# A change to a kernel

A Trainium2 kernel in raw Bass for eight cores. Each change is traced through the code before it is run; then its result is given, and at the end why.

## The inputs

From the reference program:

~~~python
kernel_name = 'mk_prb_d1_jaxref_1024_a4d800'
def setup_inputs(seed: int = 0):
    np.random.seed(seed)
    _w = jnp.asarray
    def _L0_attn_setup():
        import jax, jax.numpy as jnp
        import numpy as np
        B, S, H = (2, 8192, 1024)
        NUM_HEADS = 16
        HEAD_DIM = H // NUM_HEADS
        KERNEL = 7
        DILATION = 1
        SCALE = 1.0 / np.sqrt(HEAD_DIM)
        key = jax.random.key(seed)
        ks = jax.random.split(key, 9)
        init = 0.02
        return {'hidden_states': jax.random.normal(ks[0], (B, S, H), dtype=jnp.float32), 'w_q': jax.random.normal(ks[1], (H, H), dtype=jnp.float32) * init, 'b_q': jnp.zeros((H,), dtype=jnp.float32), 'w_k': jax.random.normal(ks[2], (H, H), dtype=jnp.float32) * init, 'b_k': jnp.zeros((H,), dtype=jnp.float32), 'w_v': jax.random.normal(ks[3], (H, H), dtype=jnp.float32) * init, 'b_v': jnp.zeros((H,), dtype=jnp.float32), 'w_o': jax.random.normal(ks[4], (H, H), dtype=jnp.float32) * init, 'b_o': jnp.zeros((H,), dtype=jnp.float32)}
    _L0_attn_in = _L0_attn_setup()
    def _L0_ffn_setup():
        import jax, jax.numpy as jnp
        import numpy as np
        EPS = 1e-05
        @jax.custom_vjp
        def ste_quantize(w):
            scale = jnp.maximum(jnp.mean(jnp.abs(w)), EPS)
            return jnp.clip(jnp.round(w / scale), -1.0, 1.0)
        def _ste_fwd(w):
            return (ste_quantize(w), None)
        def _ste_bwd(_, g):
            return (g,)
        ste_quantize.defvjp(_ste_fwd, _ste_bwd)
        key = jax.random.key(seed)
        k1, k2 = jax.random.split(key)
        x = jax.random.normal(k1, (8, 8192, 1024), dtype=jnp.float32)
        weight = jax.random.normal(k2, (1024, 1024), dtype=jnp.float32) * 0.02
        return {'x': x, 'weight': weight}
    _L0_ffn_in = _L0_ffn_setup()
    _d = {
        "L0_attn_hidden_states": _L0_attn_in["hidden_states"],
        "L0_attn_w_q": _L0_attn_in["w_q"],
        "L0_attn_b_q": _L0_attn_in["b_q"],
        "L0_attn_w_k": _L0_attn_in["w_k"],
        "L0_attn_b_k": _L0_attn_in["b_k"],
        "L0_attn_w_v": _L0_attn_in["w_v"],
        "L0_attn_b_v": _L0_attn_in["b_v"],
        "L0_attn_w_o": _L0_attn_in["w_o"],
        "L0_attn_b_o": _L0_attn_in["b_o"],
        "L0_ffn_weight": _L0_ffn_in["weight"],
    }
    _x0 = _d["L0_attn_hidden_states"]
    _d["L0_attn_hidden_states"] = jax.random.normal(jax.random.fold_in(jax.random.key(seed), 1), (2, 16384, 1024), dtype=_x0.dtype)
    del _x0
    return _d
~~~

## The kernel

This version passes the check below.

~~~python
import contextlib
import ml_dtypes
import numpy as np
import concourse.bass as bass
import concourse.mybir as mybir
from concourse.bass_utils import run_bass_kernel_spmd
F32 = mybir.dt.float32
BF16 = mybir.dt.bfloat16
AF = mybir.ActivationFunctionType
ALU = mybir.AluOpType
AX = mybir.AxisListType
H = 1024
NC = 8
OWN = 4096
BQ = 58
BK = 64
TQ = 2 * BQ
KW = 128
NW = 36
NBLK = 71
BW = 4
NB = 9
NT = OWN // 128
NXT = 33
ROWS = 128 * NXT
RING = 1536
XW = 2048
AR = 384
NEG = -1.0e30
TQB = BW * TQ
KB = TQB + 6
ROW = 64 + BQ
def n_q(b):
    return min(TQB, OWN - TQB * b)
def n_blk(w):
    return min(2, NBLK - 2 * w)
def n_k(b):
    return BQ * (min(2 * BW, NBLK - 2 * BW * b) - 1) + BK
def last_tile(b):
    return (TQB * b + n_k(b) - 1) // 128
def last_window(t):
    return (128 * t + 127) // TQ
def out_step(t):
    return last_window(t) + 1
def out_tile(s):
    return next((t for t in range(NT) if out_step(t) == s), None)
def qk_of(s):
    b, j = divmod(s + 6, BW)
    return (b, 2 * j) if 2 <= b < NB else None
def tile_steps():
    at = {}
    for i in range(NXT - 1, 7, -1):
        b = next(b for b in range(NB) if last_tile(b) >= i)
        at[i] = min(BW * b - 7, at.get(i + 1, NW) - 1)
    at[8], at[9] = 0, 1
    return at
TILE_STEP = tile_steps()
def x_tiles(s):
    return [i for i in range(8, NXT) if TILE_STEP[i] == s]
def xend():
    reads = [(TQB * b, n_k(b)) for b in range(NB)] + [(TQB * b + 3, n_q(b)) for b in range(NB)]
    reads += [(BQ * j, BK) for j in range(NBLK)] + [(128 * t + 3, 128) for t in range(NT)]
    return max(u % RING + n for u, n in reads)
XEND = xend()
def build_program():
    nc = bass.Bass("TRN2", target_bir_lowering=False)
    x_h = nc.dram_tensor("x", [ROWS, H], F32, kind="ExternalInput").ap()
    w_h = {n: nc.dram_tensor(n, [H, H], F32, kind="ExternalInput").ap() for n in ("wq", "wk", "wo", "wft")}
    w_h["wv"] = nc.dram_tensor("wv", [256, 4 * H], F32, kind="ExternalInput").ap()
    bias_h = nc.dram_tensor("bias", [128, 24], F32, kind="ExternalInput").ap()
    bo_h = nc.dram_tensor("bo", [128, H], F32, kind="ExternalInput").ap()
    id_h = nc.dram_tensor("idm", [128, 128], BF16, kind="ExternalInput").ap()
    mk_h = nc.dram_tensor("mk", [128, 3 * BK], F32, kind="ExternalInput").ap()
    out_h = nc.dram_tensor("out", [OWN, H], F32, kind="ExternalOutput").ap()
    NR = 2
    with contextlib.ExitStack() as st:
        def sb(name, cols, dt):
            return st.enter_context(nc.sbuf_tensor(name, [128, cols], dt))
        def ps(name, cols):
            return st.enter_context(nc.psum_tensor(name, [128, cols], F32))
        def sem(name):
            return st.enter_context(nc.semaphore("s_" + name))
        w_b = {n: sb(n + "_b", 8 * H, BF16) for n in ("wq", "wk", "wv", "wo", "wft")}
        xnt = sb("xnt", 8 * XW, BF16)
        qt = [sb(f"qt{k}", 8 * TQB, BF16) for k in range(2)]
        kt = [sb(f"kt{k}", 8 * KB, BF16) for k in range(2)]
        v_sb = [sb(f"v{k}", H, BF16) for k in range(2)]
        x_sb = [sb(f"x{k}", H, F32) for k in range(3)]
        xn = [sb(f"xn{k}", H, BF16) for k in range(2)]
        sm = [sb(f"sm{k}", H, F32) for k in range(2)]
        en = [sb(f"en{k}", H, BF16) for k in range(2)]
        et = [sb(f"et{k}", H, BF16) for k in range(2)]
        att = sb("att", 8 * AR, BF16)
        xr = [sb(f"xr{k}", H, F32) for k in range(NR)]
        brow = sb("brow", H, F32)
        neg = [sb(f"neg{k}", H, BF16) for k in range(2)]
        idm = sb("idm_sb", 128, BF16)
        mk = sb("mk_sb", 3 * BK, F32)
        bias = sb("bias_sb", 24, F32)
        bq8 = sb("bq8", 8, F32)
        ones = sb("ones", 128, F32)
        cst = sb("cst", 2, F32)
        bst = [sb(f"bst{k}", 12, F32) for k in range(2)]
        mv = [sb(f"mv{k}", 4, F32) for k in range(2)]
        nmx = [sb(f"nmx{k}", 16, F32) for k in range(2)]
        den = [sb(f"den{k}", 16, F32) for k in range(2)]
        rec = [sb(f"rec{k}", 16, F32) for k in range(2)]
        wab = sb("wab", 16, F32)
        p_p, p_s, p_a, p_t = ps("p_p", 1536), ps("p_s", 1024), ps("p_a", 1024), ps("p_t", 512)
        t_bank = [p_t[:, :].bitcast(BF16), p_a[:, 0:512].bitcast(BF16)]
        xnt_c = xnt[:, :].rearrange("p (c n) -> p c n", c=8, n=XW)
        wf32 = ([att[:, 0:2 * H].bitcast(F32).rearrange("p (a n) -> p a n", a=2, n=512)]
                + [xnt_c[:, 2 * k:2 * k + 2, 1024:2048].bitcast(F32) for k in range(4)]
                + [brow[:, :].rearrange("p (a n) -> p a n", a=2, n=512)]
                + [xr[k][:, :].rearrange("p (a n) -> p a n", a=2, n=512) for k in range(2)])
        x_mem = [x_sb[0], x_sb[1], x_sb[2], sm[0], sm[1]]
        x_slot = [i if i < 5 else i - 5 if i < 8 else (i - 8) % 3 for i in range(NXT)]
        x_use = [sum(x_slot[j] == x_slot[i] for j in range(i + 1)) for i in range(NXT)]
        x_prev = [max((j for j in range(i) if x_slot[j] == x_slot[i]), default=None) for i in range(NXT)]
        s_x = [sem(f"x{k}") for k in range(5)]
        s_xr = [sem(f"xr{k}") for k in range(NR)]
        s_st = [sem(f"st{k}") for k in range(NR)]
        s_wq = [sem(f"wq{c}") for c in range(8)]
        s_wk = [sem(f"wk{c}") for c in range(8)]
        s_wv = [sem(f"wv{c}") for c in range(4)]
        s_wo = [sem(f"wo{c}") for c in range(4)]
        s_wf = [sem(f"wf{k}") for k in range(8)]
        s_idm, s_bias, s_mk, s_bo = sem("idm"), sem("bias"), sem("mk"), sem("bo")
        s_cst, s_bq8, s_zero = sem("cst"), sem("bq8"), sem("zero")
        s_stat, s_mv, s_ln, s_rstd, s_xn = sem("stat"), sem("mv"), sem("ln"), sem("rstd"), sem("xn")
        s_txn, s_xnt = sem("txn"), sem("xnt")
        s_qj, s_kj, s_vj = sem("qj"), sem("kj"), sem("vj")
        s_qe, s_ke, s_ve, s_ka = sem("qe"), sem("ke"), sem("ve"), sem("ka")
        s_s, s_add, s_nmx, s_exp, s_rec, s_en = (sem("s"), sem("add"), sem("nmx"), sem("exp"),
                                                 sem("rec"), sem("en"))
        s_te, s_et, s_av, s_att, s_o, s_out, s_xrb = (sem("te"), sem("et"), sem("av"), sem("att"), sem("o"),
                                                      sem("out"), sem("xrb"))
        s_wad, s_wsum, s_wtot, s_wsc, s_wthr = (sem("wad"), sem("wsum"), sem("wtot"),
                                                sem("wsc"), sem("wthr"))
        s_wdn, s_tern, s_last = sem("wdn"), sem("tern"), sem("last")
        block = st.enter_context(nc.Block())
        def xcols(k, u, n):
            return xnt[:, k * XW + u % RING:k * XW + u % RING + n]
        def wrapped(i):
            return max(0, min(128, XEND - RING - 128 * (i % 12))) if i >= RING // 128 else 0
        def k_done(b, c):
            return (s_ka, 8 * b + c + 1) if b < 2 else (s_ke, 8 * (b - 2) + c + 1)
        order = [("q", n) for n in range(8)] + [("k", n) for n in range(8)] + [("q", n) for n in range(8, 16)]
        order += [("k", n) for n in range(8, 16)] + [("v", 0), ("v", 1)]
        for s in range(NW + 1):
            if s + 1 < NW:
                order += [("v", 2 * s + 2 + j) for j in range(n_blk(s + 1))]
            n = 8 * qk_of(s)[0] + qk_of(s)[1] if qk_of(s) else None
            if qk_of(s):
                order += [("q", n), ("k", n)]
            if out_tile(s) is not None:
                order.append(("o", 2 * out_tile(s)))
            if qk_of(s):
                order.append(("q", n + 1))
            if out_tile(s) is not None:
                order.append(("o", 2 * out_tile(s) + 1))
            if qk_of(s):
                order.append(("k", n + 1))
        bank_of = {job: 512 * (n % 3) for n, job in enumerate(order)}
        @block.sync
        def _(e):
            def x_load(i):
                if x_prev[i] is not None:
                    e.wait_ge(s_xn, x_prev[i] + 1)
                e.dma_start(x_mem[x_slot[i]][:, :], x_h[128 * i:128 * i + 128, :]).then_inc(s_x[x_slot[i]], 16)
            def xr_load(t):
                if t >= NR:
                    e.wait_ge(s_st[t % NR], 16 * (t // NR))
                e.dma_start(xr[t % NR][:, :], x_h[128 * t + 3:128 * t + 131, :]).then_inc(s_xr[t % NR], 16)
            x_load(0)
            x_load(1)
            e.dma_start(idm[:, :], id_h[:, :]).then_inc(s_idm, 16)
            x_load(2)
            x_load(3)
            e.dma_start(bias[:, :], bias_h[:, :]).then_inc(s_bias, 16)
            e.wait_ge(s_wq[4], 16)
            x_load(4)
            x_load(5)
            e.wait_ge(s_wq[7], 16)
            x_load(6)
            x_load(7)
            e.dma_start(mk[:, :], mk_h[:, :]).then_inc(s_mk, 16)
            e.wait_ge(s_wk[5], 16)
            for k in range(8):
                e.dma_start(wf32[k], w_h["wft"][128 * k:128 * k + 128, :].rearrange(
                    "p (a n) -> p a n", a=2, n=512)).then_inc(s_wf[k], 16)
            e.wait_ge(s_wv[1], 16)
            x_load(8)
            x_load(9)
            x_load(10)
            for s in range(NW):
                t = out_tile(s)
                for i in x_tiles(s):
                    if i + 3 < NXT:
                        x_load(i + 3)
                if s == 0:
                    e.wait_ge(s_tern, 8)
                    e.dma_start(brow[:, :], bo_h[:, :]).then_inc(s_bo, 16)
                    xr_load(0)
                    xr_load(1)
                if t is not None and 1 <= t and t + 1 < NT:
                    xr_load(t + 1)
            for j in range(2):
                e.wait_ge(s_out, 2 * NT - 1 + j)
                e.dma_start(out_h[128 * (NT - 1):, 512 * j:512 * j + 512],
                            xr[(NT - 1) % NR][:, 512 * j:512 * j + 512]).then_inc(s_last, 16)
            for t in range(NT - 1 - NR, NT - 1):
                e.wait_ge(s_st[t % NR], 16 * (t // NR + 1))
            e.wait_ge(s_last, 32)
        @block.gpsimd
        def _(e):
            def store(t):
                e.wait_ge(s_out, 2 * t + 2)
                e.dma_start(out_h[128 * t:128 * t + 128, :], xr[t % NR][:, :]).then_inc(s_st[t % NR], 16)
            def xr_bias(t):
                e.wait_ge(s_xr[t % NR], 16 * (t // NR + 1))
                e.tensor_tensor(xr[t % NR][:, :], xr[t % NR][:, :], brow[:, :], ALU.add).then_inc(s_xrb, 1)
            e.wait_ge(s_x[1], 16)
            for c in range(8):
                e.dma_start(w_b["wq"][:, H * c:H * c + H], w_h["wq"][128 * c:128 * c + 128, :]).then_inc(s_wq[c], 16)
            for c in range(8):
                e.dma_start(w_b["wk"][:, H * c:H * c + H], w_h["wk"][128 * c:128 * c + 128, :]).then_inc(s_wk[c], 16)
            e.wait_ge(s_wf[5], 16)
            for n in range(4):
                j, a = divmod(n, 2)
                e.dma_start(w_b["wv"][:, 4096 * j + 2048 * a:4096 * j + 2048 * a + 2048],
                            w_h["wv"][128 * j:128 * j + 128, 2048 * a:2048 * a + 2048]).then_inc(s_wv[n], 16)
            for n in range(4):
                e.dma_start(w_b["wo"][:, 2 * n * H:2 * n * H + 2 * H].rearrange("p (c n) -> p c n", c=2, n=H),
                            w_h["wo"][256 * n:256 * n + 256, :].rearrange("(c p) n -> p c n", c=2, p=128)
                            ).then_inc(s_wo[n], 16)
            e.wait_ge(s_bo, 16)
            xr_bias(0)
            for t in range(NT - 1):
                xr_bias(t + 1)
                store(t)
        @block.tensor
        def _(e):
            evicted = []
            t_free = [(s_xnt, 0), (s_xnt, 0)]
            def next_bank(job, ev, count):
                n = len(evicted)
                assert order[n] == job
                if n >= 3:
                    e.wait_ge(*evicted[n - 3])
                evicted.append((ev, count))
                return bank_of[job]
            def next_t(m, ev, count):
                if t_free[m][1]:
                    e.wait_ge(*t_free[m])
                t_free[m] = (ev, count)
                return t_bank[m]
            def xn_by_pe(i):
                e.wait_ge(s_xn, i + 1)
                if i == 0:
                    e.wait_ge(s_idm, 16)
                p = next_t(i % 2 if i < 8 else 0, s_xnt, i + 1)
                for c in range(8):
                    op = e.transpose(p[:, KW * c:KW * c + KW], xn[i % 2][:, 128 * c:128 * c + 128], idm[:, :])
                op.then_inc(s_txn, 1)
            def e_by_pe(w):
                e.wait_ge(s_en, w + 1)
                p = next_t(0, s_et, w + 1)
                for c in range(8):
                    op = e.transpose(p[:, KW * c:KW * c + KW], en[w % 2][:, KW * c:KW * c + KW], idm[:, :])
                op.then_inc(s_te, 1)
            def q_job(b, c):
                bank = next_bank(("q", 8 * b + c), s_qe, 8 * b + c + 1)
                if b == 0:
                    e.wait_ge(s_wq[c], 16)
                if c == 0:
                    e.wait_ge(s_xnt, last_tile(b) + 1)
                for k in range(8):
                    op = e.matmul(p_p[:, bank:bank + n_q(b)], w_b["wq"][:, c * H + 128 * k:c * H + 128 * k + 128],
                                  xcols(k, TQB * b + 3, n_q(b)), start=(k == 0), stop=(k == 7))
                op.then_inc(s_qj, 1)
            def k_job(b, c):
                bank = next_bank(("k", 8 * b + c), *k_done(b, c))
                if b == 0:
                    e.wait_ge(s_wk[c], 16)
                for k in range(8):
                    op = e.matmul(p_p[:, bank:bank + n_k(b)], w_b["wk"][:, c * H + 128 * k:c * H + 128 * k + 128],
                                  xcols(k, TQB * b, n_k(b)), start=(k == 0), stop=(k == 7))
                op.then_inc(s_kj, 1)
            def v_job(w, j):
                bank = next_bank(("v", 2 * w + j), s_ve, 2 * w + j + 1)
                if w == 0 and j == 0:
                    for n in range(4):
                        e.wait_ge(s_wv[n], 16)
                for k in range(8):
                    for par in range(2):
                        op = e.matmul(p_p[64 * par:64 * par + 64, bank:bank + 512], xcols(k, TQ * w + BQ * j, BK),
                                      w_b["wv"][:, 4096 * par + 512 * k:4096 * par + 512 * k + 512],
                                      start=(k == 0), stop=(k == 7))
                op.then_inc(s_vj, 1)
            def scores(w):
                b, a = divmod(w, BW)
                if a == 0:
                    e.wait_ge(s_qe, 8 * b + 8)
                    e.wait_ge(*k_done(b, 7))
                if w >= 1:
                    e.wait_ge(s_add, w)
                else:
                    e.wait_ge(s_zero, 1)
                for c in range(8):
                    for j in range(n_blk(w)):
                        for par in range(2):
                            rows = slice(64 * par, 64 * par + 64)
                            at = a * TQ + BQ * j
                            op = e.matmul(p_s[64 * j:64 * j + BQ, 512 * par + BK * c:512 * par + BK * c + BK],
                                          qt[b % 2][rows, c * TQB + at:c * TQB + at + BQ],
                                          kt[b % 2][rows, c * KB + at:c * KB + at + BK],
                                          start=True, stop=True)
                op.then_inc(s_s, 1)
            def att_v(w):
                e.wait_ge(s_et, w + 1)
                e.wait_ge(s_ve, 2 * w + n_blk(w))
                if w >= 1:
                    e.wait_ge(s_att, w)
                else:
                    e.wait_ge(s_xnt, 8)
                    e.wait_ge(s_wsc, 1)
                for c in range(8):
                    for j in range(n_blk(w)):
                        for par in range(2):
                            h = (c + 4 * par) % 8
                            rows = slice(64 * par, 64 * par + 64)
                            at = 512 * (h // 4) + TQ * (h % 4) + BQ * j
                            op = e.matmul(p_a[rows, at:at + BQ],
                                          v_sb[w % 2][rows, 512 * j + 64 * h:512 * j + 64 * h + 64],
                                          et[w % 2][rows, KW * h + 64 * j:KW * h + 64 * j + BQ],
                                          start=True, stop=True)
                op.then_inc(s_av, 1)
            def out_job(t, j):
                bank = next_bank(("o", 2 * t + j), s_out, 2 * t + j + 1)
                if t == 0 and j == 0:
                    e.wait_ge(s_tern, 8)
                for k in range(8):
                    e.matmul(p_p[:, bank:bank + 512], xcols(k, 128 * t + 3, 128),
                             w_b["wft"][:, k * H + 512 * j:k * H + 512 * j + 512], start=(k == 0), stop=False)
                if t == 0 and j == 0:
                    for n in range(4):
                        e.wait_ge(s_wo[n], 16)
                e.wait_ge(s_att, last_window(t) + 1)
                for k in range(8):
                    op = e.matmul(p_p[:, bank:bank + 512],
                                  att[:, k * AR + 128 * t % AR:k * AR + 128 * t % AR + 128],
                                  w_b["wo"][:, k * H + 512 * j:k * H + 512 * j + 512],
                                  start=False, stop=(k == 7))
                op.then_inc(s_o, 1)
            for i in range(4):
                xn_by_pe(i)
            for c in range(8):
                q_job(0, c)
            for c in range(8):
                k_job(0, c)
                if c in (2, 4, 6):
                    xn_by_pe(c // 2 + 3)
            xn_by_pe(7)
            scores(0)
            for c in range(8):
                q_job(1, c)
                if c == 1:
                    scores(1)
            for c in range(8):
                k_job(1, c)
                if c == 1:
                    e.wait_ge(s_wsum, 1)
                    e.matmul(p_a[:, 512:513], ones[:, :], wab[:, 8:9], start=True, stop=True).then_inc(s_wtot, 1)
                if c == 2:
                    scores(2)
                if c == 3:
                    e_by_pe(0)
            e_by_pe(1)
            v_job(0, 0)
            v_job(0, 1)
            for s in range(NW):
                t = out_tile(s)
                att_v(s)
                if 1 <= s and s + 2 < NW:
                    scores(s + 2)
                if s + 1 < NW:
                    for j in range(n_blk(s + 1)):
                        v_job(s + 1, j)
                if qk_of(s):
                    b, c = qk_of(s)
                    q_job(b, c)
                if 1 <= s and s + 1 < NW:
                    e_by_pe(s + 1)
                if qk_of(s):
                    k_job(b, c)
                if t is not None:
                    out_job(t, 0)
                for i in x_tiles(s):
                    xn_by_pe(i)
                if qk_of(s):
                    q_job(b, c + 1)
                if t is not None:
                    out_job(t, 1)
                if qk_of(s):
                    k_job(b, c + 1)
            out_job(NT - 1, 0)
            out_job(NT - 1, 1)
        @block.vector
        def _(e):
            def stats(i):
                xs, bs, m = x_mem[x_slot[i]], bst[i % 2], mv[i % 2]
                e.wait_ge(s_x[x_slot[i]], 16 * x_use[i])
                for k in range(2):
                    op = e.bn_stats(bs[:, 6 * k:6 * k + 6], xs[:, 512 * k:512 * k + 512])
                op.then_inc(s_stat, 1)
                e.wait_ge(s_stat, i + 1)
                if i >= 2:
                    e.wait_ge(s_xn, i - 1)
                e.bn_aggr(m[:, 0:2], bs[:, 0:12]).then_inc(s_mv, 1)
            def normalise(i):
                m = mv[i % 2]
                e.wait_ge(s_rstd, i + 1)
                if i >= 2:
                    e.wait_ge(s_txn, i - 1)
                e.tensor_scalar(xn[i % 2][:, :], x_mem[x_slot[i]][:, :], m[:, 0:1], m[:, 3:4],
                                ALU.subtract, ALU.mult).then_inc(s_xn, 1)
            def k_evict(b, c):
                n = 8 * b + c
                bank = bank_of["k", n]
                e.wait_ge(s_kj, n + 1)
                if c == 0:
                    e.wait_ge(s_s, BW * (b - 1))
                e.tensor_scalar(kt[b % 2][:, c * KB:c * KB + n_k(b)], p_p[:, bank:bank + n_k(b)],
                                bias[:, 8 + c:9 + c], None, ALU.add).then_inc(s_ke, 1)
            def mask_max(w):
                mt = 0 if w == 0 else (2 if w == NW - 1 else 1)
                m = sm[w % 2]
                e.wait_ge(s_s, w + 1)
                if w == 0:
                    e.wait_ge(s_mk, 16)
                    e.wait_ge(s_xn, 5)
                if w >= 2:
                    e.wait_ge(s_en, w - 1)
                e.tensor_tensor(m[0:ROW, :].rearrange("p (h n) -> p h n", h=16, n=BK),
                                p_s[0:ROW, :].rearrange("p (h n) -> p h n", h=16, n=BK),
                                mk[0:ROW, BK * mt:BK * mt + BK][:, None, :].broadcast_to([ROW, 16, BK]),
                                ALU.add).then_inc(s_add, 1)
                e.wait_ge(s_add, w + 1)
                if w >= 2:
                    e.wait_ge(s_exp, w - 1)
                e.tensor_reduce(nmx[w % 2][0:ROW, :], m[0:ROW, :].rearrange("p (h n) -> p h n", h=16, n=BK),
                                AX.X, ALU.max, negate=True).then_inc(s_nmx, 1)
            def weights(w):
                e.wait_ge(s_exp, w + 1)
                e.reciprocal(rec[w % 2][0:ROW, :], den[w % 2][0:ROW, :]).then_inc(s_rec, 1)
                e.wait_ge(s_rec, w + 1)
                if w >= 2:
                    e.wait_ge(s_te, w - 1)
                else:
                    e.wait_ge(s_zero, 1)
                e.tensor_tensor(en[w % 2][0:ROW, :].rearrange("p (c r n) -> p r c n", c=8, r=2, n=BK),
                                sm[w % 2][0:ROW, :].rearrange("p (r c n) -> p r c n", c=8, r=2, n=BK),
                                rec[w % 2][0:ROW, :].rearrange("p (r c) -> p r c", c=8, r=2)[:, :, :, None]
                                .broadcast_to([ROW, 2, 8, BK]),
                                ALU.mult).then_inc(s_en, 1)
            def e_copy(w):
                e.wait_ge(s_te, w + 1)
                if w >= 2:
                    e.wait_ge(s_av, w - 1)
                e.tensor_copy(et[w % 2][:, :], t_bank[0][:, :]).then_inc(s_et, 1)
            def att_evict(w):
                first = TQ * w
                n = min(TQ, OWN - first)
                at = first % AR
                old = (first + n - 1 - AR) // 128
                e.wait_ge(s_av, w + 1)
                if old >= 0:
                    e.wait_ge(s_o, 2 * old + 2)
                to = att[:, :].rearrange("p (r c n) -> p r c n", r=2, c=4, n=AR)
                of = p_a[:, :].rearrange("p (r n) -> p r n", r=2, n=512)[:, :, 0:4 * TQ].rearrange(
                    "p r (c n) -> p r c n", c=4, n=TQ)
                bv = bias[:, 16:24].rearrange("p (r c) -> p r c", r=2, c=4)[:, :, :, None]
                m = min(n, AR - at)
                op = e.tensor_tensor(to[:, :, :, at:at + m], of[:, :, :, 0:m], bv.broadcast_to([128, 2, 4, m]), ALU.add)
                if m < n:
                    op = e.tensor_tensor(to[:, :, :, 0:n - m], of[:, :, :, m:n],
                                         bv.broadcast_to([128, 2, 4, n - m]), ALU.add)
                op.then_inc(s_att, 1)
            def out_half(t, j):
                bank = bank_of["o", 2 * t + j]
                e.wait_ge(s_o, 2 * t + 1 + j)
                e.wait_ge(s_xrb, t + 1)
                e.tensor_tensor(xr[t % NR][:, 512 * j:512 * j + 512], p_p[:, bank:bank + 512],
                                xr[t % NR][:, 512 * j:512 * j + 512], ALU.add).then_inc(s_out, 1)
            def parts(t):
                return t.rearrange("p (a n) -> p a n", a=2, n=512)
            def signs(k):
                up, dn = parts(w_b["wft"][:, k * H:(k + 1) * H]), parts(neg[k % 2][:, :])
                if k >= 2:
                    e.wait_ge(s_tern, k - 1)
                e.tensor_scalar(up, wf32[k], wab[:, 10:11], wab[:, 9:10], ALU.is_gt, ALU.mult)
                e.tensor_scalar(dn, wf32[k], wab[:, 11:12], wab[:, 9:10], ALU.is_lt, ALU.mult).then_inc(s_wdn, 1)
            def ternary(k):
                up, dn = parts(w_b["wft"][:, k * H:(k + 1) * H]), parts(neg[k % 2][:, :])
                e.wait_ge(s_wdn, k + 1)
                e.tensor_tensor(up, up, dn, ALU.subtract).then_inc(s_tern, 1)
            def wf_abs(k):
                e.wait_ge(s_wf[k], 16)
                e.tensor_reduce(wab[:, k:k + 1], wf32[k], AX.XY, ALU.add,
                                apply_absolute_value=True).then_inc(s_wad, 1)
            e.memset(cst[:, 0:1], 1e-5)
            e.memset(cst[:, 1:2], -0.5).then_inc(s_cst, 1)
            e.memset(ones[:, :], 1.0)
            e.memset(en[0][:, :], 0.0)
            e.memset(en[1][:, :], 0.0)
            e.memset(p_s[:, :], 0.0).then_inc(s_zero, 1)
            stats(0)
            stats(1)
            normalise(0)
            stats(2)
            normalise(1)
            stats(3)
            normalise(2)
            normalise(3)
            e.wait_ge(s_bias, 16)
            e.tensor_scalar_mul(bq8[:, :], bias[:, 0:8], 0.125).then_inc(s_bq8, 1)
            for i in range(4, 8):
                stats(i)
                normalise(i)
            mask_max(0)
            wf_abs(0)
            wf_abs(1)
            mask_max(1)
            for k in range(2, 6):
                wf_abs(k)
            weights(0)
            wf_abs(6)
            wf_abs(7)
            e.wait_ge(s_wad, 8)
            e.tensor_reduce(wab[:, 8:9], wab[:, 0:8], AX.X, ALU.add).then_inc(s_wsum, 1)
            e.wait_ge(s_wtot, 1)
            e.tensor_scalar(wab[:, 9:10], p_a[:, 512:513], 1.0 / (H * H), 1e-5, ALU.mult,
                            ALU.max).then_inc(s_wsc, 1)
            e.wait_ge(s_wsc, 1)
            e.tensor_scalar_mul(wab[:, 10:11], wab[:, 9:10], 0.5)
            e.tensor_scalar_mul(wab[:, 11:12], wab[:, 9:10], -0.5).then_inc(s_wthr, 1)
            e.wait_ge(s_wthr, 1)
            signs(0)
            mask_max(2)
            signs(1)
            ternary(0)
            e_copy(0)
            signs(2)
            ternary(1)
            weights(1)
            for k in range(3, 5):
                signs(k)
                ternary(k - 1)
            e_copy(1)
            signs(5)
            ternary(4)
            weights(2)
            for s in range(NW):
                t, x_now = out_tile(s), x_tiles(s)
                att_evict(s)
                if 1 <= s and s + 2 < NW:
                    mask_max(s + 2)
                for i in x_now[:1]:
                    stats(i)
                if 1 <= s and s + 1 < NW:
                    e_copy(s + 1)
                if qk_of(s):
                    b, c = qk_of(s)
                    k_evict(b, c)
                for i in x_now[:1]:
                    normalise(i)
                if s == 0:
                    for k in range(6, 8):
                        signs(k)
                        ternary(k - 1)
                    ternary(7)
                if t is not None:
                    out_half(t, 0)
                for i in x_now[1:]:
                    stats(i)
                    normalise(i)
                if 1 <= s and s + 2 < NW:
                    weights(s + 2)
                if t is not None:
                    out_half(t, 1)
                if qk_of(s):
                    k_evict(b, c + 1)
            out_half(NT - 1, 0)
            out_half(NT - 1, 1)
        @block.scalar
        def _(e):
            def root(i):
                m = mv[i % 2]
                e.wait_ge(s_mv, i + 1)
                e.activation(m[:, 2:3], m[:, 1:2], AF.Ln, bias=cst[:, 0:1]).then_inc(s_ln, 1)
                e.wait_ge(s_ln, i + 1)
                e.activation(m[:, 3:4], m[:, 2:3], AF.Exp, scale=cst[:, 1:2]).then_inc(s_rstd, 1)
            def xnt_copy(i):
                p = t_bank[i % 2 if i < 8 else 0][:, :].rearrange("p (c n) -> p c n", c=8, n=KW)
                at = 128 * (i % 12)
                e.wait_ge(s_txn, i + 1)
                if i == 8:
                    e.wait_ge(s_tern, 5)
                if i >= 12:
                    e.wait_ge(s_o, 2 * (i - 12) + 2)
                op = e.copy(xnt_c[:, :, at:at + 128], p)
                if wrapped(i):
                    op = e.copy(xnt_c[:, :, RING + at:RING + at + wrapped(i)], p[:, :, 0:wrapped(i)])
                op.then_inc(s_xnt, 1)
            def k_evict(b, c):
                n = 8 * b + c
                bank = bank_of["k", n]
                e.wait_ge(s_kj, n + 1)
                e.activation(kt[b][:, c * KB:c * KB + n_k(b)], p_p[:, bank:bank + n_k(b)],
                             AF.Identity, bias=bias[:, 8 + c:9 + c]).then_inc(s_ka, 1)
            def q_evict(b, c):
                n = 8 * b + c
                bank = bank_of["q", n]
                e.wait_ge(s_qj, n + 1)
                if n == 0:
                    e.wait_ge(s_bq8, 1)
                if b >= 2 and c == 0:
                    e.wait_ge(s_s, BW * (b - 1))
                e.activation(qt[b % 2][:, c * TQB:c * TQB + n_q(b)], p_p[:, bank:bank + n_q(b)],
                             AF.Identity, bias=bq8[:, c:c + 1], scale=0.125).then_inc(s_qe, 1)
            def v_evict(w, j):
                n = 2 * w + j
                bank = bank_of["v", n]
                e.wait_ge(s_vj, n + 1)
                if w >= 2:
                    e.wait_ge(s_av, w - 1)
                e.copy(v_sb[w % 2][:, 512 * j:512 * j + 512], p_p[:, bank:bank + 512]).then_inc(s_ve, 1)
            def exps(w, of):
                e.wait_ge(s_nmx, w + 1)
                if w >= 2:
                    e.wait_ge(s_rec, w - 1)
                m = sm[w % 2]
                for h in of:
                    op = e.activation(m[0:ROW, BK * h:BK * h + BK], m[0:ROW, BK * h:BK * h + BK], AF.Exp,
                                      bias=nmx[w % 2][0:ROW, h:h + 1], accum_out=den[w % 2][0:ROW, h:h + 1])
                if 15 in of:
                    op.then_inc(s_exp, 1)
            e.wait_ge(s_cst, 1)
            e.activation(wab[:, 12:13], cst[:, 0:1], AF.Ln)
            e.activation(wab[:, 13:14], cst[:, 0:1], AF.Exp)
            for i in range(4):
                root(i)
                if i >= 1:
                    xnt_copy(i - 1)
            xnt_copy(3)
            for c in range(8):
                q_evict(0, c)
            for c in range(8):
                k_evict(0, c)
                if c in (0, 1, 4, 6):
                    root((4, 5, None, None, 6, None, 7)[c])
                if c in (2, 4, 6):
                    xnt_copy(c // 2 + 3)
            xnt_copy(7)
            parts = [(w, range(h, min(h + 3, 16))) for w in range(3) for h in range(0, 16, 3)]
            for n in range(16):
                if n < 8:
                    q_evict(1, n)
                else:
                    k_evict(1, n - 8)
                exps(*parts[n])
            exps(*parts[16])
            v_evict(0, 0)
            exps(*parts[17])
            v_evict(0, 1)
            for s in range(NW):
                x_now = x_tiles(s)
                if s + 1 < NW:
                    v_evict(s + 1, 0)
                if 1 <= s and s + 2 < NW:
                    exps(s + 2, range(2))
                if s + 1 < NW and n_blk(s + 1) == 2:
                    v_evict(s + 1, 1)
                if 1 <= s and s + 2 < NW:
                    exps(s + 2, range(2, 3))
                if qk_of(s):
                    b, c = qk_of(s)
                    q_evict(b, c)
                for i in x_now[:1]:
                    root(i)
                if 1 <= s and s + 2 < NW:
                    exps(s + 2, range(3, 10))
                for i in x_now[:1]:
                    xnt_copy(i)
                for i in x_now[1:]:
                    root(i)
                    xnt_copy(i)
                if 1 <= s and s + 2 < NW:
                    exps(s + 2, range(10, 13))
                if qk_of(s):
                    q_evict(b, c + 1)
                if 1 <= s and s + 2 < NW:
                    exps(s + 2, range(13, 16))
    return nc
def make_masks(core):
    t = (np.arange(128) % 64)[:, None]
    j = np.arange(BK)[None, :]
    band = (j >= t) & (j <= t + 6)
    m = np.stack([band, band, band])
    half = NC // 2
    if core % half == 0:
        m[0][:64, :3] = False
    if core % half == half - 1:
        m[2][:64, OWN + 3 - TQ * (NW - 1):] = False
    add = np.where(m, np.float32(0.0), np.float32(NEG)).astype(np.float32)
    return np.ascontiguousarray(add.transpose(1, 0, 2).reshape(128, 3 * BK))
def kernel(L0_attn_hidden_states, L0_attn_w_q, L0_attn_b_q, L0_attn_w_k, L0_attn_b_k,
           L0_attn_w_v, L0_attn_b_v, L0_attn_w_o, L0_attn_b_o, L0_ffn_weight):
    x = np.ascontiguousarray(np.asarray(L0_attn_hidden_states, dtype=np.float32).reshape(-1, H))
    n_tok = x.shape[0]
    assert n_tok == NC * OWN
    xp = np.concatenate([np.zeros((3, H), np.float32), x,
                         np.zeros((ROWS - OWN - 3, H), np.float32)], axis=0)
    def by_columns(w):
        w = np.asarray(w, np.float32).reshape(8, 128, 8, 128)
        return np.ascontiguousarray(w.transpose(2, 1, 0, 3).reshape(H, H))
    def by_parity(w):
        w = np.asarray(w, np.float32).reshape(8, 128, 8, 2, 64)
        return np.ascontiguousarray(w.transpose(3, 1, 0, 2, 4).reshape(256, 4 * H))
    def vec(b):
        return np.asarray(b, np.float32).reshape(8, 128).T
    shared = {
        "wq": by_columns(L0_attn_w_q),
        "wk": by_columns(L0_attn_w_k),
        "wv": by_parity(L0_attn_w_v),
        "wo": np.ascontiguousarray(L0_attn_w_o, dtype=np.float32),
        "wft": np.ascontiguousarray(np.asarray(L0_ffn_weight, np.float32).T),
        "bias": np.ascontiguousarray(np.concatenate(
            [vec(L0_attn_b_q), vec(L0_attn_b_k), vec(L0_attn_b_v)], axis=1)),
        "bo": np.ascontiguousarray(np.broadcast_to(
            np.asarray(L0_attn_b_o, np.float32).reshape(1, H), (128, H))),
    }
    nc = build_program()
    in_maps = []
    for c in range(NC):
        in_maps.append({**shared, "idm": np.eye(128).astype(ml_dtypes.bfloat16), "x": np.ascontiguousarray(xp[c * OWN:c * OWN + ROWS]),
                        "mk": make_masks(c)})
    res = run_bass_kernel_spmd(nc, in_maps, core_ids=list(range(NC)))
    out = np.concatenate([r["out"] for r in res.results], axis=0)
    return out.reshape(2, n_tok // 2, H).astype(np.float32)
~~~

## The check

Each version is built for the chip and then run in the instruction-level simulator with its race detector on. The run must end, and the outputs must be finite and agree with the reference within bounds. A version can fail by a data race, a semaphore race, a deadlock, NaN or inf, wrong values, a read of memory that it has not written, or a refusal by the build. The simulator fills memory that was never written with NaN and refuses most reads of bytes that still belong to an earlier tile.

## Change 1, to the kernel above

~~~diff
--- before.py
+++ after.py
@@ -310,11 +310,13 @@
                 for c in range(8):
                     for j in range(n_blk(w)):
                         for par in range(2):
+                            h = (c + 4 * par) % 8
                             rows = slice(64 * par, 64 * par + 64)
                             at = a * TQ + BQ * j
-                            op = e.matmul(p_s[64 * j:64 * j + BQ, 512 * par + BK * c:512 * par + BK * c + BK],
-                                          qt[b % 2][rows, c * TQB + at:c * TQB + at + BQ],
-                                          kt[b % 2][rows, c * KB + at:c * KB + at + BK],
+                            to = KW * h + BK * par
+                            op = e.matmul(p_s[64 * j:64 * j + BQ, to:to + BK],
+                                          qt[b % 2][rows, h * TQB + at:h * TQB + at + BQ],
+                                          kt[b % 2][rows, h * KB + at:h * KB + at + BK],
                                           start=True, stop=True)
                 op.then_inc(s_s, 1)
             def att_v(w):
@@ -337,12 +339,17 @@
                                           start=True, stop=True)
                 op.then_inc(s_av, 1)
             def out_job(t, j):
+                feed_forward(t, j)
+                attention_out(t, j)
+            def feed_forward(t, j):
                 bank = next_bank(("o", 2 * t + j), s_out, 2 * t + j + 1)
                 if t == 0 and j == 0:
                     e.wait_ge(s_tern, 8)
                 for k in range(8):
                     e.matmul(p_p[:, bank:bank + 512], xcols(k, 128 * t + 3, 128),
                              w_b["wft"][:, k * H + 512 * j:k * H + 512 * j + 512], start=(k == 0), stop=False)
+            def attention_out(t, j):
+                bank = bank_of["o", 2 * t + j]
                 if t == 0 and j == 0:
                     for n in range(4):
                         e.wait_ge(s_wo[n], 16)
@@ -381,7 +388,14 @@
             v_job(0, 1)
             for s in range(NW):
                 t = out_tile(s)
+                if s == NW - 1:
+                    out_job(t, 0)
+                    out_job(t, 1)
+                    for j in range(2):
+                        feed_forward(t + 1, j)
                 att_v(s)
+                if s == NW - 1:
+                    break
                 if 1 <= s and s + 2 < NW:
                     scores(s + 2)
                 if s + 1 < NW:
@@ -404,8 +418,8 @@
                     out_job(t, 1)
                 if qk_of(s):
                     k_job(b, c + 1)
-            out_job(NT - 1, 0)
-            out_job(NT - 1, 1)
+            for j in range(2):
+                attention_out(NT - 1, j)
         @block.vector
         def _(e):
             def stats(i):
@@ -459,10 +473,9 @@
                     e.wait_ge(s_te, w - 1)
                 else:
                     e.wait_ge(s_zero, 1)
-                e.tensor_tensor(en[w % 2][0:ROW, :].rearrange("p (c r n) -> p r c n", c=8, r=2, n=BK),
-                                sm[w % 2][0:ROW, :].rearrange("p (r c n) -> p r c n", c=8, r=2, n=BK),
-                                rec[w % 2][0:ROW, :].rearrange("p (r c) -> p r c", c=8, r=2)[:, :, :, None]
-                                .broadcast_to([ROW, 2, 8, BK]),
+                e.tensor_tensor(en[w % 2][0:ROW, :].rearrange("p (h n) -> p h n", h=16, n=BK),
+                                sm[w % 2][0:ROW, :].rearrange("p (h n) -> p h n", h=16, n=BK),
+                                rec[w % 2][0:ROW, :][:, :, None].broadcast_to([ROW, 16, BK]),
                                 ALU.mult).then_inc(s_en, 1)
             def e_copy(w):
                 e.wait_ge(s_te, w + 1)
@@ -563,6 +576,11 @@
             weights(2)
             for s in range(NW):
                 t, x_now = out_tile(s), x_tiles(s)
+                if s == NW - 1:
+                    out_half(t, 0)
+                    out_half(t, 1)
+                    att_evict(s)
+                    break
                 att_evict(s)
                 if 1 <= s and s + 2 < NW:
                     mask_max(s + 2)
~~~

### Trace

1. The hunks, in order.
 - `scores`: adds `h = (c + 4 * par) % 8`; the `p_s` column becomes `KW * h + BK * par`, and the `qt` and `kt` chunk becomes h instead of c.
 - `out_job` is split into `feed_forward` (`next_bank`, eight `wft` matmuls) and `attention_out` (bank from `bank_of`, waits on `s_wo` and `s_att`, eight `wo` matmuls, `s_o`).
 - Tensor loop: at s = 35, `out_job(t, 0)`, `out_job(t, 1)` and `feed_forward(t + 1, j)` come before `att_v`, then `break`.
 - Tensor tail: only `attention_out(NT - 1, j)` is left.
 - `weights`: `en`, `sm` and `rec` are all viewed as 16 heads by 64.
 - Vector loop: at s = 35, both `out_half` calls precede `att_evict`, then `break`.

2. Score coverage. For par 0, c = 0..7 gives h = 0..7; for par 1, h = 4,5,6,7,0,1,2,3. Columns are 128h + 64par: par 0 takes 0,128,..,896 and par 1 takes 64,192,..,960. All sixteen 64-wide blocks of the 1024 columns are written once per block j. The largest end is 960 + 64 = 1024. No block crosses column 512, because 128·3 + 64 + 64 = 512. Each matmul stays inside one bank.

3. Score meaning. Chunk h of `qt` holds features 128h..128h+127, and partitions 64par..64par+63 are head 2h+par. The column block is 64(2h+par), so block index equals head number. The old layout was 512par + 64c, parity-major. Which readers rely on the order? `mask_max` adds one mask to every block and reduces per block. `exps` uses `BK * h` with `nmx` and `den` column h, per block. Only `weights` permuted, and it is the hunk that changed.

4. `weights`. The old output was 128c + 64r from input 512r + 64c. The new one copies block g to block g, scaled by `rec` column g. `en` block 2h+par therefore holds head 2h+par, the same content as before. `e_by_pe` transposes columns 128c, putting parity on partition halves; `att_v` reads `et[rows, KW*h + 64j ...]` with rows = 64par. That still selects head 2h+par, and `v_sb` uses the same h. The shapes are [122,16,64] on all three operands, with `rec` of [122,16] broadcast on the last axis. Operands are SBUF and begin at partition 0. Values agree.

5. Unwritten or stale bytes in `p_s`. `e.memset(p_s[:, :], 0.0)` covers partitions 58..63, and `scores(0)` waits `s_zero`. For w = 35, `n_blk` is 71 - 70 = 1, so partitions 64..121 keep window 34's finite scores, under the same layout. `att_v(35)` reads j = 0 only. Closed.

6. Waits of the new `qt`/`kt` reads. Could chunk h = 4 be read by c = 0 before it is evicted? At a = 0 the code waits `s_qe` at 8b+8 and `k_done(b, 7)`, all eight chunks, before any matmul. The overwrite waits on `s_s`, raised by the last matmul in `scores`. Closed.

7. PSUM flags and row tiles in `scores`. Every matmul has start and stop, so a cleared bit harms nothing. The Trainium skill states that two TensorE writes from different row tiles into one bank × quadrant collide if they run together. Formerly par fixed the bank. Now par 0 is in bank 0 and par 1 in bank 1 for c = 0..3, and swapped for c = 4..7. With two blocks the switch runs c=3 j=1 par=1 (bank 1, partitions 64..), then c=4 j=0 par=0 (bank 1, partitions 0..57): different quadrants, neighbouring in issue. The same-quadrant pair, c=3 j=0 par=1 and c=4 j=0 par=0, is three matmuls apart.

8. The same place at w = 35, with one block: c=3 par=1 writes bank 1 partitions 0..57 from row tile 64, and the next matmul, c=4 par=0, writes bank 1 partitions 0..57 from row tile 0. Likewise c=3 par=0 and c=4 par=1 share bank 0, one matmul apart. The columns are disjoint (448..511 of bank 1 against 0..63). On silicon this is a real hazard. The matmuls start and finish in program order, but that does not exclude simultaneous writes. Whether the simulator's detector treats two writes of one in-order engine as a bank conflict is not settled by the printed lines. It stays open as a possible B.

9. Tile numbers at s = 35. `out_step(30)` = 3967//116 + 1 = 35, and `out_step(31)` = 4095//116 + 1 = 36. So t = 30 and t + 1 = 31 = NT - 1. The order list ends v70, o58, o59 (s=34), o60, o61 (s=35), o62, o63 (s=36). `qk_of(34)` and later give b = 10, hence None. The calls to `next_bank` come in that order, so the assertion holds.

10. Waits at the end, tensor side. o60 waits `s_ve` 71 (v70, evicted by the scalar engine in its s = 34). o61 waits `s_out` 59, o62 waits 60, o63 waits 61. Could o63's wait deadlock, standing before `att_v(35)`? 61 comes from `out_half(30, 0)`, which the vector loop now runs before `att_evict(35)`. It needs `s_o` 61 from `attention_out(30, 0)`, already issued, and `s_xrb` 31. The vector reorder is exactly what unlocks it.

11. `attention_out(30, j)` waits `s_att` 35, given by `att_evict(34)` in the prior trip. `s_xrb` 31: `xr_bias(30)` follows store(28) on GpSimd; `xr_load(30)` waits that store, which needs `s_out` 58. None waits on s = 35. For tile 31, `xr_load(31)` needs store(29), hence `s_out` 60, also earlier. No cycle.

12. `att_v(35)` waits `s_et` 36 and `s_ve` 71, both from trip 34, and `s_att` 35. Then `att_evict(35)` gets `s_av` 36; first = 4060, n = 36, columns 220..255, old = 3711//128 = 28, so `s_o` 58 is long met. Tile 30 reads att columns 0..127, tile 31 reads 128..255; the write is disjoint from tile 30. `attention_out(31, 0)` waits `s_att` 36. Closed.

13. Two groups stay open: o62 and o63 occupy different banks of `p_p` since bank is 512·(n%3). `att_v(35)` writes `p_a`. No later job starts in either bank, so accumulation survives. `attention_out` takes the same bank through `bank_of`. `s_o` runs 61, 62, 63, 64, matching `out_half`.

14. What the breaks skip. `x_tiles(35)` is empty, as tile 32 has step at most 4·8 - 7 = 25 and earlier tiles less. `scores`, `v_job`, `e_by_pe`, `mask_max`, `weights` and `e_copy` are all guarded off at s = 35. The outputs of t = 30 moved up. Scalar at s = 35 does nothing. `xnt` columns for tile 31 were copied long before and nothing later overwrites them.

15. Weighing. Layout, bank order, counts and final ordering all close. The riskiest new access is the p_s write at the c = 3 to c = 4 switch in window 35, closed for ordering only by the tensor queue's program order. A pass is expected, with a PSUM bank conflict as the residual risk.

Verdict before the run: it passes the check (chance of passing: 85 in 100).

### Result

The version failed with a data race.

~~~text
PsumBankConflict: PSUM bank conflict (core 0): PE WRITE(p_s) and the earlier PE WRITE(p_s) both use PSUM bank 4, partitions 0-31, and nothing orders them: the earlier instruction is PE instruction #206 and engine PE is only synchronized with PE instructions through #184. PSUM collision: two Tensor Engine matmuls from different row tiles (stationary operands at SBUF partitions 64 and 0, tiling mode 64x64) write the same PSUM bank quadrant (partitions 0-57 and 0-57) without ordering. The PE array runs different row tiles of one tiling mode concurrently; on trn2 this is NRT error 1004 (PSUM_COLLISION) at 4 or more fp32 columns per matmul and silently wrong sums at 1-2 columns.
Prior Instruction I-603 :  PE Matmult out=[dt.float32@p_s_set+960:[[1024, 58], [1, 64]]] in=[dt.bfloat16@kt0_set+243930:[[3760, 64], [1, 64]], dt.bfloat16@qt0_set+240816:[[3712, 64], [1, 58]]] start_tensor_calc=True stop_tensor_calc=True tile_size=(64, 64) tile_position=(64, 0) 
Current Instruction I-606 :  PE Matmult out=[dt.float32@p_s_set+512:[[1024, 58], [1, 64]]] in=[dt.bfloat16@kt0_set+1880:[[3760, 64], [1, 64]], dt.bfloat16@qt0_set+1856:[[3712, 64], [1, 58]]] start_tensor_calc=True stop_tensor_calc=True tile_size=(64, 64) tile_position=(0, 0) 
Prior Instruction Traceback:
  File
~~~

## Trying a fix

Steps 7 and 8 found this fault. The message shows step 7's two-block pair: +960 is c=3, par=1, h=7, and +512 is c=4, par=0, h=4, both with j=0 in bank 4. The stationary operands start at partitions 64 and 0. The PE needs a completion wait at each crossing, where queue order alone is insufficient.

~~~diff
--- before.py
+++ after.py
@@ -139,4 +139,5 @@
                                                 sem("wsc"), sem("wthr"))
         s_wdn, s_tern, s_last = sem("wdn"), sem("tern"), sem("last")
+        s_half = sem("half")
         block = st.enter_context(nc.Block())
         def xcols(k, u, n):
@@ -309,4 +310,6 @@
                     e.wait_ge(s_zero, 1)
                 for c in range(8):
+                    if c == 4:
+                        e.wait_ge(s_half, w + 1)
                     for j in range(n_blk(w)):
                         for par in range(2):
@@ -319,4 +322,6 @@
                                           kt[b % 2][rows, h * KB + at:h * KB + at + BK],
                                           start=True, stop=True)
+                    if c == 3:
+                        op.then_inc(s_half, 1)
                 op.then_inc(s_s, 1)
             def att_v(w):
~~~

Each window raises s_half once, on its last c=3 matmul, and c=4 waits for w + 1. Within either half, par keeps its own bank. Between windows, s_add already orders the return to c=0. att_v separates par by output partitions 0-63 and 64-127. The increment precedes its wait, so no deadlock arises. One more semaphore stays within the 256 on the core, of which some are reserved. The remaining risk is a hidden fault in the reordered final window, whose counts nevertheless close. Chance of passing: 91 in 100.

The patched version passed the check.

The pass confirms that one wait per window, with `s_half` raised by the last c = 3 matmul, orders the two row tiles; the patched version was not run on a chip. It cures the fault and keeps the head-ordered scores and the reordered last window. It gives up any overlap of matmuls across the c = 3 to c = 4 crossing. The printed code shows no other place to mend.

## Why change 1 failed

The rule, from the Trainium skill's PSUM page: different row tiles may not access one bank × quadrant at once, and software must order them. Before the change, `512 * par + BK * c` tied each parity, and so each row tile, to one bank. A chip would be exposed to the same collision: that page reports error 1004 at 4 or more fp32 columns, and these writes have 64. This kernel on a chip: not run.

The trace in hindsight. Step 15 failed, and steps 7 and 8 stopped short: step 7 cited the rule and found the pair, then left it unresolved. Step 8 called the detector's treatment "not settled". Step 15 closed the access "only by the tensor queue's program order". Step 8 rightly said that in-order start and completion do not exclude simultaneous writes; the false assumption, in step 15, was that program order might still satisfy the check.

The TensorE page adds that row tiles run concurrently, with starts about 4 ns apart, so two intervening matmuls order nothing. The failing version's loop holds no wait between c = 3 and c = 4. The fault thus occurs already in the first window, not specially in window 35.

Step 8 also miscounted: with one block, c = 3 par = 0 and c = 4 par = 1 have two matmuls between them. The end-of-loop reordering in steps 9 to 14 stays in the patched version, which passed.

To carry over. When a change remaps the output columns of matmuls whose stationary operands start at different partitions, list (row tile, PSUM bank, quadrant) for each write. Two row tiles of one tiling mode in one bank × quadrant need a wait or an explicit drain between them; TensorE program order does not supply it.
